# Hot-table selection phase: half-split residual parts, double-buffered id loads, and the dense transpose moved behind the first hot table

A Trainium2 kernel in raw Bass, reviewed for correctness before it was run.

## The reference

~~~python
import numpy as np
import jax
import jax.numpy as jnp
def _softmax(x, axis=-1):
    return jax.nn.softmax(x, axis=axis)
def _gelu(x):
    return jax.nn.gelu(x, approximate=True)
def _silu(x):
    return jax.nn.silu(x)
def _sigmoid(x):
    return jax.nn.sigmoid(x)
def _layernorm(x, axis=-1, eps=1e-05):
    m = jnp.mean(x, axis=axis, keepdims=True)
    v = jnp.var(x, axis=axis, keepdims=True)
    return (x - m) / jnp.sqrt(v + eps)
def _scatter_add(tgt, idx, src, axis=0):
    return tgt.at[idx].add(src)
def _segment_sum(src, seg, n):
    return jax.ops.segment_sum(src, seg, n)
kernel_name = 'mk_dlrm_tower_d1_rec_r8_ad517f'
def setup_inputs(seed: int=0):
    np.random.seed(seed)
    _w = jnp.asarray
    def _rec_inputs():
        import jax
        import jax.numpy as jnp
        _tk = jax.random.key(seed)
        ids = jnp.stack([jax.random.randint(jax.random.fold_in(_tk, 200 + f), (512,), 0, v, jnp.int32) for f, v in enumerate([1000, 12500, 1000, 12500, 1000, 1250, 12500, 12500, 125000, 12500, 12500, 12500, 1250, 1000, 1250, 12500, 1000, 1000, 12500, 1250, 1000, 1000, 1000, 1000, 1000, 1000])], axis=1)
        tbl_0 = 0.05 * jax.random.normal(jax.random.fold_in(_tk, 500 + 0), (1000, 128), jnp.float32)
        tbl_1 = 0.05 * jax.random.normal(jax.random.fold_in(_tk, 500 + 1), (12500, 128), jnp.float32)
        tbl_2 = 0.05 * jax.random.normal(jax.random.fold_in(_tk, 500 + 2), (1000, 128), jnp.float32)
        tbl_3 = 0.05 * jax.random.normal(jax.random.fold_in(_tk, 500 + 3), (12500, 128), jnp.float32)
        tbl_4 = 0.05 * jax.random.normal(jax.random.fold_in(_tk, 500 + 4), (1000, 128), jnp.float32)
        tbl_5 = 0.05 * jax.random.normal(jax.random.fold_in(_tk, 500 + 5), (1250, 128), jnp.float32)
        tbl_6 = 0.05 * jax.random.normal(jax.random.fold_in(_tk, 500 + 6), (12500, 128), jnp.float32)
        tbl_7 = 0.05 * jax.random.normal(jax.random.fold_in(_tk, 500 + 7), (12500, 128), jnp.float32)
        tbl_8 = 0.05 * jax.random.normal(jax.random.fold_in(_tk, 500 + 8), (125000, 128), jnp.float32)
        tbl_9 = 0.05 * jax.random.normal(jax.random.fold_in(_tk, 500 + 9), (12500, 128), jnp.float32)
        tbl_10 = 0.05 * jax.random.normal(jax.random.fold_in(_tk, 500 + 10), (12500, 128), jnp.float32)
        tbl_11 = 0.05 * jax.random.normal(jax.random.fold_in(_tk, 500 + 11), (12500, 128), jnp.float32)
        tbl_12 = 0.05 * jax.random.normal(jax.random.fold_in(_tk, 500 + 12), (1250, 128), jnp.float32)
        tbl_13 = 0.05 * jax.random.normal(jax.random.fold_in(_tk, 500 + 13), (1000, 128), jnp.float32)
        tbl_14 = 0.05 * jax.random.normal(jax.random.fold_in(_tk, 500 + 14), (1250, 128), jnp.float32)
        tbl_15 = 0.05 * jax.random.normal(jax.random.fold_in(_tk, 500 + 15), (12500, 128), jnp.float32)
        tbl_16 = 0.05 * jax.random.normal(jax.random.fold_in(_tk, 500 + 16), (1000, 128), jnp.float32)
        tbl_17 = 0.05 * jax.random.normal(jax.random.fold_in(_tk, 500 + 17), (1000, 128), jnp.float32)
        tbl_18 = 0.05 * jax.random.normal(jax.random.fold_in(_tk, 500 + 18), (12500, 128), jnp.float32)
        tbl_19 = 0.05 * jax.random.normal(jax.random.fold_in(_tk, 500 + 19), (1250, 128), jnp.float32)
        tbl_20 = 0.05 * jax.random.normal(jax.random.fold_in(_tk, 500 + 20), (1000, 128), jnp.float32)
        tbl_21 = 0.05 * jax.random.normal(jax.random.fold_in(_tk, 500 + 21), (1000, 128), jnp.float32)
        tbl_22 = 0.05 * jax.random.normal(jax.random.fold_in(_tk, 500 + 22), (1000, 128), jnp.float32)
        tbl_23 = 0.05 * jax.random.normal(jax.random.fold_in(_tk, 500 + 23), (1000, 128), jnp.float32)
        tbl_24 = 0.05 * jax.random.normal(jax.random.fold_in(_tk, 500 + 24), (1000, 128), jnp.float32)
        tbl_25 = 0.05 * jax.random.normal(jax.random.fold_in(_tk, 500 + 25), (1000, 128), jnp.float32)
        _rk = jax.random.fold_in(_tk, 7)
        r_dense_features = -0.000520686 + 1.00062 * jax.random.normal(jax.random.fold_in(_rk, 101), (512, 128), jnp.float32)
        W_top1 = 0.0405887 * jax.random.normal(jax.random.fold_in(_tk, 801), (607, 512), jnp.float32)
        W_top2 = 0.0441942 * jax.random.normal(jax.random.fold_in(_tk, 802), (512, 256), jnp.float32)
        W_top3 = 0.0625 * jax.random.normal(jax.random.fold_in(_tk, 803), (256, 1), jnp.float32)
        b_top1 = jnp.zeros((512,), jnp.float32)
        b_top2 = jnp.zeros((256,), jnp.float32)
        return (r_dense_features, ids, tbl_0, tbl_1, tbl_2, tbl_3, tbl_4, tbl_5, tbl_6, tbl_7, tbl_8, tbl_9, tbl_10, tbl_11, tbl_12, tbl_13, tbl_14, tbl_15, tbl_16, tbl_17, tbl_18, tbl_19, tbl_20, tbl_21, tbl_22, tbl_23, tbl_24, tbl_25, W_top1, b_top1, W_top2, b_top2, W_top3)
    r_dense_features, ids, tbl_0, tbl_1, tbl_2, tbl_3, tbl_4, tbl_5, tbl_6, tbl_7, tbl_8, tbl_9, tbl_10, tbl_11, tbl_12, tbl_13, tbl_14, tbl_15, tbl_16, tbl_17, tbl_18, tbl_19, tbl_20, tbl_21, tbl_22, tbl_23, tbl_24, tbl_25, W_top1, b_top1, W_top2, b_top2, W_top3 = _rec_inputs()
    def _L0_rec_setup():
        import jax, jax.numpy as jnp
        import numpy as np
        NUM_SPARSE = 26
        EMBED_DIM = 128
        BATCH = 2048
        key = jax.random.key(seed)
        k1, k2 = jax.random.split(key)
        dense_features = jax.random.normal(k1, (BATCH, EMBED_DIM), dtype=jnp.float32)
        sparse_features = jax.random.normal(k2, (BATCH, NUM_SPARSE, EMBED_DIM), dtype=jnp.float32)
        return {'dense_features': dense_features, 'sparse_features': sparse_features}
    _L0_rec_all = _L0_rec_setup()
    _L0_rec_in = {k: v for k, v in _L0_rec_all.items() if k in ()}
    del _L0_rec_all
    return {'r_dense_features': r_dense_features, 'ids': ids, 'tbl_0': tbl_0, 'tbl_1': tbl_1, 'tbl_2': tbl_2, 'tbl_3': tbl_3, 'tbl_4': tbl_4, 'tbl_5': tbl_5, 'tbl_6': tbl_6, 'tbl_7': tbl_7, 'tbl_8': tbl_8, 'tbl_9': tbl_9, 'tbl_10': tbl_10, 'tbl_11': tbl_11, 'tbl_12': tbl_12, 'tbl_13': tbl_13, 'tbl_14': tbl_14, 'tbl_15': tbl_15, 'tbl_16': tbl_16, 'tbl_17': tbl_17, 'tbl_18': tbl_18, 'tbl_19': tbl_19, 'tbl_20': tbl_20, 'tbl_21': tbl_21, 'tbl_22': tbl_22, 'tbl_23': tbl_23, 'tbl_24': tbl_24, 'tbl_25': tbl_25, 'W_top1': W_top1, 'b_top1': b_top1, 'W_top2': W_top2, 'b_top2': b_top2, 'W_top3': W_top3}
def reference(r_dense_features, ids, tbl_0, tbl_1, tbl_2, tbl_3, tbl_4, tbl_5, tbl_6, tbl_7, tbl_8, tbl_9, tbl_10, tbl_11, tbl_12, tbl_13, tbl_14, tbl_15, tbl_16, tbl_17, tbl_18, tbl_19, tbl_20, tbl_21, tbl_22, tbl_23, tbl_24, tbl_25, W_top1, b_top1, W_top2, b_top2, W_top3):
    import jax
    import jax.numpy as jnp
    def _L0_rec_ref(dense_features, sparse_features):
        import jax, jax.numpy as jnp
        import numpy as np
        NUM_SPARSE = 26
        EMBED_DIM = 128
        BATCH = 2048
        F = NUM_SPARSE + 1
        combined = jnp.concatenate([dense_features[:, None, :], sparse_features], axis=1)
        interactions = jnp.einsum('bfd,bgd->bfg', combined, combined)
        iu, ju = jnp.triu_indices(F, k=1)
        interactions_flat = interactions[:, iu, ju]
        return jnp.concatenate([dense_features, interactions_flat], axis=1)
    e = jnp.stack([tbl_0[ids[:, 0]], tbl_1[ids[:, 1]], tbl_2[ids[:, 2]], tbl_3[ids[:, 3]], tbl_4[ids[:, 4]], tbl_5[ids[:, 5]], tbl_6[ids[:, 6]], tbl_7[ids[:, 7]], tbl_8[ids[:, 8]], tbl_9[ids[:, 9]], tbl_10[ids[:, 10]], tbl_11[ids[:, 11]], tbl_12[ids[:, 12]], tbl_13[ids[:, 13]], tbl_14[ids[:, 14]], tbl_15[ids[:, 15]], tbl_16[ids[:, 16]], tbl_17[ids[:, 17]], tbl_18[ids[:, 18]], tbl_19[ids[:, 19]], tbl_20[ids[:, 20]], tbl_21[ids[:, 21]], tbl_22[ids[:, 22]], tbl_23[ids[:, 23]], tbl_24[ids[:, 24]], tbl_25[ids[:, 25]]], axis=1)
    z = _L0_rec_ref(r_dense_features, e)
    z = z.reshape(z.shape[0], -1)
    h = jnp.concatenate([z, r_dense_features], axis=1)
    h = jnp.maximum(h @ W_top1 + b_top1, 0.0)
    h = jnp.maximum(h @ W_top2 + b_top2, 0.0)
    y = h @ W_top3
    return y
_drawn_inputs = setup_inputs
def setup_inputs(seed=0):
    import zlib
    import numpy as np
    out = dict(_drawn_inputs(seed))
    spreads = {'b_top1': (0.0, 0.1), 'b_top2': (0.0, 0.1)}
    factors = {}
    for name, (base, spread) in spreads.items():
        noise = np.random.default_rng([zlib.crc32(name.encode()), seed]).standard_normal(out[name].shape)
        drawn = base * np.exp(spread * noise) if base else spread * noise
        out[name] = jnp.asarray(drawn.astype(out[name].dtype))
    for name, factor in factors.items():
        out[name] = (out[name] * factor).astype(out[name].dtype)
    return out
~~~

## The kernel before

This version passed the check below.

~~~python
from contextlib import ExitStack
import concourse.bass as bass
from concourse import mybir
B = 512
D = 128
VOCAB = [1000, 12500, 1000, 12500, 1000, 1250, 12500, 12500, 125000, 12500, 12500, 12500, 1250, 1000,
         1250, 12500, 1000, 1000, 12500, 1250, 1000, 1000, 1000, 1000, 1000, 1000]
NT = len(VOCAB)
F = NT + 1
P = 128
T = B // P
QS = 32
SLOTS = P // 4
H1, H2 = 512, 256
N1, N2 = H1 // P, H2 // P
WARM = 10
HOT_FROM = [0, 0, 0, 0, 0, 0, 1]
HOT = len(HOT_FROM)
HOT_ROWS = min(VOCAB)
HR = 8
HP = HOT_ROWS // HR
HOT_TABLES = [i for i in range(NT) if VOCAB[i] == HOT_ROWS][:HOT]
TABLES = HOT_TABLES + [i for i in range(NT) if i not in HOT_TABLES]
FEATURES = [0] + [1 + i for i in TABLES]
NG = 6
FIRST_GATHERED = [sum(t >= start for start in HOT_FROM) for t in range(T)]
STARTS = [[first, first + 4, first + 8, first + 12, first + 16, NT - 1, NT] for first in FIRST_GATHERED]
GROUPS = [[range(starts[g], starts[g + 1]) for g in range(NG)] for starts in STARTS]
SHIFTS = (F - 1) // 2
ZROWS = F + SHIFTS
PAIRS = F * SHIFTS
PC = 3
KP = PAIRS // PC
PF = F // PC
WHOLE = [(0, F, 0), (F, ZROWS, 0)]
PIECES, _row = [], 0
for _c in range(PC):
    _end = PF * (_c + 1) + SHIFTS
    PIECES += [(_row, min(F, _end), _row)] * (_row < F) + [(max(F, _row), _end, max(F, _row) - F)] * (_end > F)
    _row = _end
TURNS = [0, 1, 2, 3, 4, 5]
ITEMS = [("dense",)]
for _i in range(HOT):
    ITEMS += [("hot", _i)] + [("group", 0, _g) for _g in range(NG) if TURNS[_g] == _i]
ITEMS += [("group", _t, _g) for _t in range(1, T) for _g in range(NG)]
BANKS, _turned = [], 0
for _item in ITEMS:
    BANKS.append(2 + _item[1] % 2 if _item[0] == "hot" else _turned % 2)
    _turned += _item[0] != "hot"
FILL = [[(0,), (1, 2), (3,), (), (4, 5)]] * (T - 2) + [[(0,), (1,), (2,), (3,), (4, 5)], [()] * 5]
EYE, HOT_ROW, W3, B1, B2 = 0, P, P + HR, P + HR + N2, P + HR + N2 + N1
PACKED = B2 + N2
BY_VECTOR = (1, 2, 5)
def by_vector(item):
    return item[0] == "group" and item[1] > 0 and item[2] in BY_VECTOR
def hot_columns(i):
    return slice(HOT_FROM[i] * P, B)
def copies(n, vector):
    return sum(by_vector(x) == vector for x in ITEMS[: n + 1])
def hot_done(i):
    return ITEMS.index(("hot", i)) + 1
def zs_done(t, c):
    if t < T - 1:
        return len(WHOLE) * (t + 1)
    return len(WHOLE) * t + sum(first < PF * (c + 1) + SHIFTS for first, _, _ in PIECES)
def pair_rows():
    rows = []
    for f in range(F):
        for k in range(1, SHIFTS + 1):
            lo, hi = sorted((FEATURES[f], FEATURES[(f + k) % F]))
            rows.append(D + lo * F - lo * (lo + 1) // 2 + hi - lo - 1)
    return rows
def build(nc, dense, ids, hot_ids, tables, w1, w2, packed, out):
    fp32, bf16, fp16, i32 = mybir.dt.float32, mybir.dt.bfloat16, mybir.dt.float16, mybir.dt.int32
    ALU = mybir.AluOpType
    ACT = mybir.ActivationFunctionType
    with ExitStack() as ctx:
        def sb(name, shape, dt=fp32):
            return ctx.enter_context(nc.sbuf_tensor(name, shape, dt))
        def pb(name, shape):
            return ctx.enter_context(nc.psum_tensor(name, shape, fp32))
        def sem(name):
            return ctx.enter_context(nc.semaphore(name))
        idx = sb("idx", [P, T, NT], i32)
        dense_rows = sb("dense_rows", [P, T, D])
        rows = sb("rows", [P, T, NT - FIRST_GATHERED[0], D])
        xt = sb("xt", [D, T, P, F])
        small = sb("small", [P, PACKED])
        eye = small[:, EYE : EYE + P]
        hot_row = small[0:HP, HOT_ROW : HOT_ROW + HR]
        w3s = small[:, W3 : W3 + N2]
        b1s = small[:, B1 : B1 + N1]
        b2s = small[:, B2 : B2 + N2]
        ids32 = sb("ids32", [HP, HOT, B], i32)
        idb = [sb(f"idb{i}", [HP, B], fp16) for i in range(2)]
        raw = [sb(f"raw{i}", [HP, HR * D]) for i in range(2)]
        rest = sb("rest", [HP, HR * D])
        parts = [sb(f"parts{i}", [HP, 3, HR * D], bf16) for i in range(2)]
        onehot = [sb(f"onehot{i}", [HP, HR, B], bf16) for i in range(2)]
        idle = sb("idle", [P, 512], bf16)
        zs = sb("zs", [P, ZROWS * QS])
        flat = sb("flat", [P, PAIRS])
        pairs = sb("pairs", [KP, PC, P])
        w1s = sb("w1s", [P, 2 + PC, H1])
        w1d = sb("w1d", [P, H1])
        w2s = sb("w2s", [P, N1, H2])
        h1 = sb("h1", [P, N1, P])
        h2 = sb("h2", [P, N2, P])
        y = sb("y", [1, B])
        p_tr = [pb(f"p_tr{i}", [P, 512]) for i in range(2)]
        p_gram = pb("p_gram", [P, SLOTS * QS])
        p_pair = pb("p_pair", [P, 512])
        p_h1 = [pb(f"p_h1{i}", [P, 512]) for i in range(2)]
        p_h2 = pb("p_h2", [P, 512])
        p_h2s = [p_h2[:, 0:P], p_pair[:, 3 * P : 4 * P]]
        p_items = p_tr + p_h1
        p_last_pairs = [p_pair, p_tr[0], p_tr[1]]
        s_ids = sem("s_ids")
        s_first_ids = sem("s_first_ids")
        s_hot_ids = sem("s_hot_ids")
        s_dense = sem("s_dense")
        s_small = sem("s_small")
        s_w1 = sem("s_w1")
        s_w2 = sem("s_w2")
        s_raw = [sem(f"s_raw{i}") for i in range(2)]
        s_rows = [[sem(f"s_rows{t}_{g}") for g in range(NG)] for t in range(T)]
        s_idle = sem("s_idle")
        s_clear = sem("s_clear")
        s_w1d = sem("s_w1d")
        s_idb = sem("s_idb")
        s_hi = sem("s_hi")
        s_rest = sem("s_rest")
        s_mid = sem("s_mid")
        s_lo = sem("s_lo")
        s_onehot = sem("s_onehot")
        s_tr = sem("s_tr")
        s_act = sem("s_act")
        s_dve = sem("s_dve")
        s_gram = sem("s_gram")
        s_zs = sem("s_zs")
        s_flat = sem("s_flat")
        s_pt = sem("s_pt")
        s_pairs = sem("s_pairs")
        s_pairs_dve = sem("s_pairs_dve")
        s_l1 = sem("s_l1")
        s_h1a = sem("s_h1a")
        s_h1b = sem("s_h1b")
        s_l2 = sem("s_l2")
        s_h2a = sem("s_h2a")
        s_h2b = sem("s_h2b")
        s_l3 = sem("s_l3")
        s_y = sem("s_y")
        s_out = sem("s_out")
        block = ctx.enter_context(nc.Block())
        @block.sync
        def _(sp):
            def load_hot(i):
                table = tables[HOT_TABLES[i]].rearrange("(p k) d -> p (k d)", k=HR)
                sp.dma_start(raw[i % 2][:, :], table).then_inc(s_raw[i % 2], 16)
            sp.dma_start(idx[:, :, :], ids.rearrange("(t p) f -> p t f", p=P)).then_inc(s_ids, 16)
            load_hot(0)
            load_hot(1)
            others = hot_ids[1:, :].rearrange("(o i) b -> o i b", o=1).to_broadcast([HP, HOT - 1, B])
            sp.dma_start(ids32[:, 1:, :], others).then_inc(s_hot_ids, 16)
            sp.dma_start(w1s[:, 0:2, :], w1[0 : 2 * D, :].rearrange("(k p) n -> p k n", p=D)).then_inc(s_w1, 16)
            sp.dma_start(w1s[0:KP, 2 : 2 + PC, :], w1[2 * D :, :].rearrange("(c p) n -> p c n", p=KP)).then_inc(s_w1, 16)
            sp.dma_start(w2s[:, :, :], w2.rearrange("(k p) n -> p k n", p=P)).then_inc(s_w2, 16)
            for i in range(2, HOT):
                sp.wait_ge(s_hi, i - 1)
                sp.wait_ge(s_rest, i - 1)
                load_hot(i)
            sp.wait_ge(s_y, T)
            sp.dma_start(out.rearrange("b o -> o b"), y[:, :]).then_inc(s_out, 16)
            sp.wait_ge(s_out, 16)
        @block.gpsimd
        def _(pool):
            pool.wait_ge(s_ids, 16)
            for t in range(T):
                for g in range(NG):
                    for j in GROUPS[t][g]:
                        pool.indirect_dma_start(
                            rows[:, t, j - FIRST_GATHERED[0], :], None, tables[TABLES[j]],
                            bass.IndirectOffsetOnAxis(ap=idx[:, t, j : j + 1], axis=0),
                        ).then_inc(s_rows[t][g], 16)
        def copy_out(copy, n):
            kind, *which = ITEMS[n]
            bank = p_items[BANKS[n]]
            if kind == "group":
                t, g = which
                size, f = len(GROUPS[t][g]), 1 + GROUPS[t][g][0]
                dst = xt[:, t, :, f : f + size].rearrange("d b f -> d f b")
                return copy(dst, bank[:, 0 : size * P].rearrange("d (f b) -> d f b", f=size))
            f, t0 = (1 + which[0], HOT_FROM[which[0]]) if which else (0, 0)
            return copy(xt[:, t0:, :, f], bank[:, t0 * P :].rearrange("d (t b) -> d t b", b=P))
        @block.scalar
        def _(act):
            act.dma_start(ids32[:, 0, :], hot_ids[0:1, :].to_broadcast([HP, B])).then_inc(s_first_ids, 16)
            act.dma_start(small[:, :], packed).then_inc(s_small, 16)
            act.dma_start(dense_rows[:, :, :], dense.rearrange("(t p) d -> p t d", p=P)).then_inc(s_dense, 16)
            def copy_here(item):
                n = ITEMS.index(item)
                if not by_vector(item):
                    act.wait_ge(s_tr, n + 1)
                    copy_out(nc.scalar.copy, n).then_inc(s_act, 1)
            def ids_out(i):
                act.wait_ge(s_hot_ids if i else s_first_ids, 16)
                if i >= 2:
                    act.wait_ge(s_onehot, HR * (i - 1))
                nc.scalar.copy(idb[i % 2][:, hot_columns(i)], ids32[:, i, hot_columns(i)]).then_inc(s_idb, 1)
            def first_part(i):
                act.wait_ge(s_raw[i % 2], 16 * (i // 2 + 1))
                if i >= 2:
                    act.wait_ge(s_tr, hot_done(i - 2))
                nc.scalar.copy(parts[i % 2][:, 0, :], raw[i % 2][:, :]).then_inc(s_hi, 1)
            def second_part(i):
                act.wait_ge(s_rest, i + 1)
                nc.scalar.copy(parts[i % 2][:, 1, :], rest[:, :]).then_inc(s_mid, 1)
            ids_out(0)
            first_part(0)
            copy_here(("dense",))
            second_part(0)
            for i in range(HOT):
                if i + 1 < HOT:
                    first_part(i + 1)
                    ids_out(i + 1)
                    second_part(i + 1)
                copy_here(("hot", i))
                for g in range(NG):
                    if TURNS[g] == i:
                        copy_here(("group", 0, g))
            act.wait_ge(s_small, 16)
            for t in range(T):
                def fill(step):
                    for g in FILL[t][step]:
                        copy_here(("group", t + 1, g))
                def pick(c, end):
                    z = zs[:, :]
                    z = bass.AP(z.tensor, z.offset + QS + c * PF * (QS + 1), [z.ap[0], [QS + 1, (end - c) * PF], [QS, SHIFTS]])
                    act.wait_ge(s_zs, zs_done(t, end - 1))
                    if t:
                        act.wait_ge(s_pt, t)
                    once = flat[:, c * KP : end * KP].rearrange("p (f k) -> p f k", k=SHIFTS)
                    nc.scalar.copy(once, z).then_inc(s_flat, 1)
                fill(0)
                if t < T - 1:
                    pick(0, PC)
                    fill(1)
                    act.wait_ge(s_pt, t + 1)
                    if t:
                        act.wait_ge(s_l1, 2 * t)
                    nc.scalar.copy(pairs[:, :, :], p_pair[0:KP, 0 : PC * P].rearrange("p (c b) -> p c b", c=PC)).then_inc(s_pairs, 1)
                else:
                    def pairs_out(c):
                        act.wait_ge(s_pt, t + c + 1)
                        nc.scalar.copy(pairs[:, c, :], p_last_pairs[c][0:KP, 0:P]).then_inc(s_pairs, 1)
                    act.wait_ge(s_l1, 2 * t)
                    pick(0, 1)
                    pick(1, 2)
                    pairs_out(0)
                    pick(2, 3)
                    pairs_out(2)
                fill(2)
                act.wait_ge(s_l1, 2 * t + 1)
                if t:
                    act.wait_ge(s_l2, 2 * t)
                for n in range(N1 // 2):
                    nc.scalar.activation(h1[:, n, :], p_h1[0][:, n * P : (n + 1) * P], ACT.Relu,
                                         bias=b1s[:, n : n + 1]).then_inc(s_h1a, 1)
                fill(3)
                act.wait_ge(s_l2, 2 * t + 1)
                if t:
                    act.wait_ge(s_l3, t)
                nc.scalar.activation(h2[:, 0, :], p_h2s[0], ACT.Relu, bias=b2s[:, 0:1]).then_inc(s_h2a, 1)
                fill(4)
        @block.vector
        def _(dve):
            nc.vector.memset(idle[:, :], 0.0).then_inc(s_idle, 1)
            dve.wait_ge(s_small, 16)
            def compare(i, ks):
                dve.wait_ge(s_idb, i + 1)
                if i >= 2:
                    dve.wait_ge(s_tr, hot_done(i - 2))
                cols = hot_columns(i)
                for k in ks:
                    nc.vector.tensor_scalar(onehot[i % 2][:, k, cols], idb[i % 2][:, cols], hot_row[:, k : k + 1], None,
                                            ALU.is_equal).then_inc(s_onehot, 1)
            for i in range(HOT):
                if i == HOT // 2:
                    nc.vector.memset(p_gram[:, :], 0.0).then_inc(s_clear, 1)
                    dve.wait_ge(s_w1, 32)
                    nc.vector.tensor_add(w1d[:, :], w1s[:, 0, :], w1s[:, 1, :]).then_inc(s_w1d, 1)
                if i == 0:
                    compare(i, range(HR // 2))
                dve.wait_ge(s_hi, i + 1)
                if i:
                    dve.wait_ge(s_mid, i)
                    dve.wait_ge(s_lo, i)
                nc.vector.tensor_sub(rest[:, :], raw[i % 2][:, :], parts[i % 2][:, 0, :]).then_inc(s_rest, 1)
                compare(i, range(0 if i else HR // 2, HR))
                dve.wait_ge(s_mid, i + 1)
                dve.wait_ge(s_rest, i + 1)
                nc.vector.tensor_sub(parts[i % 2][:, 2, :], rest[:, :], parts[i % 2][:, 1, :]).then_inc(s_lo, 1)
            def results_out(t):
                row = y[:, t * P : (t + 1) * P].rearrange("o (s q) -> o q s", q=4)
                dve.wait_ge(s_l3, t + 1)
                nc.vector.tensor_copy(row, p_h2[0:1, N2 * P : (N2 + 1) * P].rearrange("o (q s) -> o q s", q=4)).then_inc(s_y, 1)
            for t in range(T):
                def fill(step):
                    for g in FILL[t][step]:
                        item = ("group", t + 1, g)
                        n = ITEMS.index(item)
                        if by_vector(item):
                            dve.wait_ge(s_tr, n + 1)
                            copy_out(nc.vector.tensor_copy, n).then_inc(s_dve, 1)
                z = zs[:, :].rearrange("p (g f) -> p g f", f=QS)
                gram = p_gram[:, :].rearrange("p (s g) -> p g s", g=QS)
                dve.wait_ge(s_gram, t + 1)
                if t:
                    dve.wait_ge(s_flat, t)
                for a, b, g in WHOLE if t < T - 1 else PIECES:
                    nc.vector.transpose(z[:, a:b, :], gram[:, g : g + b - a, :]).then_inc(s_zs, 1)
                if t == T - 1:
                    dve.wait_ge(s_pt, t + 2)
                    dve.wait_ge(s_l1, 2 * t)
                    nc.vector.tensor_copy(pairs[:, 1, :], p_last_pairs[1][0:KP, 0:P]).then_inc(s_pairs_dve, 1)
                    results_out(t - 1)
                fill(0)
                fill(1)
                fill(2)
                dve.wait_ge(s_l1, 2 * t + 2)
                if t:
                    dve.wait_ge(s_l2, 2 * t)
                for n in range(N1 // 2, N1):
                    nc.vector.tensor_scalar(h1[:, n, :], p_h1[1][:, (n - 2) * P : (n - 1) * P], b1s[:, n : n + 1], 0.0,
                                            ALU.add, ALU.max).then_inc(s_h1b, 1)
                fill(3)
                dve.wait_ge(s_l2, 2 * t + 2)
                if t:
                    dve.wait_ge(s_l3, t)
                nc.vector.tensor_scalar(h2[:, 1, :], p_h2s[1], b2s[:, 1:2], 0.0, ALU.add, ALU.max).then_inc(s_h2b, 1)
                fill(4)
                if t < T - 2:
                    results_out(t)
            results_out(T - 1)
        @block.tensor
        def _(pe):
            def bank_free(n):
                if BANKS[n] in BANKS[:n]:
                    last = max(m for m in range(n) if BANKS[m] == BANKS[n])
                    vector = by_vector(ITEMS[last])
                    pe.wait_ge(s_dve if vector else s_act, copies(last, vector))
            def features_copied(t):
                n = max(ITEMS.index(("group", t, NG - 1)), *(ITEMS.index(("hot", i)) for i in range(HOT) if HOT_FROM[i] <= t))
                pe.wait_ge(s_act, copies(n, False))
                if copies(n, True):
                    pe.wait_ge(s_dve, copies(n, True))
            def pick_hot(i):
                n = ITEMS.index(("hot", i))
                cols = hot_columns(i)
                bank_free(n)
                for j, made in enumerate((s_hi, s_mid, s_lo)):
                    pe.wait_ge(made, i + 1)
                    for k in range(HR):
                        if j == 0:
                            pe.wait_ge(s_onehot, HR * i + k + 1)
                        last = nc.tensor.matmul(p_items[BANKS[n]][:, cols], parts[i % 2][:, j, k * D : (k + 1) * D], onehot[i % 2][:, k, cols],
                                                start=j == k == 0, stop=j == 2 and k == HR - 1)
                last.then_inc(s_tr, 1)
            def turn_group(t, g):
                n = ITEMS.index(("group", t, g))
                bank_free(n)
                pe.wait_ge(s_rows[t][g], 16 * len(GROUPS[t][g]))
                for m, j in enumerate(GROUPS[t][g]):
                    last = nc.tensor.transpose(p_items[BANKS[n]][:, m * P : (m + 1) * P], rows[:, t, j - FIRST_GATHERED[0], :], eye)
                last.then_inc(s_tr, 1)
            def layer1(t, k, outputs=range(N1)):
                for n in outputs:
                    if k == 0:
                        w, x = w1d[:, n * P : (n + 1) * P], xt[:, t, :, 0].rearrange("d (s q) -> d q s", q=4)
                    else:
                        w, x = w1s[0:KP, 1 + k, n * P : (n + 1) * P], pairs[:, k - 1, :]
                    last = nc.tensor.matmul(p_h1[n // 2][:, n % 2 * P : (n % 2 + 1) * P], w, x, start=k == 0 and n % 2 == 0, stop=k == PC,
                                            skip_group_check=True)
                    if k == PC and n % 2:
                        last.then_inc(s_l1, 1)
            pe.wait_ge(s_idle, 1)
            for _ in range(WARM):
                nc.tensor.matmul(p_h1[0][:, :], idle[:, 0:P], idle[:, :], start=True, stop=True)
            pe.wait_ge(s_small, 16)
            pe.wait_ge(s_dense, 16)
            for t in range(T):
                last = nc.tensor.transpose(p_tr[0][:, t * P : (t + 1) * P], dense_rows[:, t, :], eye)
            last.then_inc(s_tr, 1)
            for i in range(HOT):
                pick_hot(i)
                for g in range(NG):
                    if TURNS[g] == i:
                        turn_group(0, g)
            def turn_pairs(c, bank):
                return nc.tensor.transpose(bank[0:KP, :], flat[:, c * KP : (c + 1) * KP], eye)
            def layer3(t):
                for k, made in enumerate((s_h2a, s_h2b)):
                    pe.wait_ge(made, t + 1)
                    last = nc.tensor.matmul(p_h2[0:1, N2 * P : (N2 + 1) * P], w3s[:, k : k + 1], h2[:, k, :],
                                            start=k == 0, stop=k == N2 - 1)
                last.then_inc(s_l3, 1)
            for t in range(T):
                def fill(step):
                    for g in FILL[t][step]:
                        turn_group(t + 1, g)
                features_copied(t)
                if t:
                    pe.wait_ge(s_zs, zs_done(t - 1, PC - 1))
                else:
                    pe.wait_ge(s_clear, 1)
                for s in range(SLOTS):
                    for q in range(4):
                        x = xt[:, t, 4 * s + q, :]
                        last = nc.tensor.matmul(p_gram[q * QS : q * QS + F, s * QS : s * QS + F], x, x, start=True, stop=True)
                last.then_inc(s_gram, 1)
                if t:
                    pe.wait_ge(s_h1a, 2 * t)
                    pe.wait_ge(s_h1b, 2 * t)
                else:
                    pe.wait_ge(s_w1d, 1)
                    pe.wait_ge(s_act, copies(ITEMS.index(("hot", HOT - 1)), False))
                fill(0)
                layer1(t, 0)
                if t == T - 1:
                    layer3(t - 1)
                fill(1)
                if t:
                    pe.wait_ge(s_pairs, t)
                pe.wait_ge(s_flat, t + 1)
                if t < T - 1:
                    for c in range(PC):
                        last = turn_pairs(c, p_pair[:, c * P : (c + 1) * P])
                    last.then_inc(s_pt, 1)
                    fill(2)
                    pe.wait_ge(s_pairs, t + 1)
                    layer1(t, 1)
                else:
                    turn_pairs(0, p_last_pairs[0][:, 0:P]).then_inc(s_pt, 1)
                    pe.wait_ge(s_flat, t + 2)
                    turn_pairs(1, p_last_pairs[1][:, 0:P]).then_inc(s_pt, 1)
                    pe.wait_ge(s_pairs, t + 1)
                    layer1(t, 1, range(N1 // 2))
                    pe.wait_ge(s_flat, t + 3)
                    turn_pairs(2, p_last_pairs[2][:, 0:P]).then_inc(s_pt, 1)
                    layer1(t, 1, range(N1 // 2, N1))
                for n in range(N1):
                    for c in range(1, PC):
                        if t == T - 1 and n == 0:
                            if c == 1:
                                pe.wait_ge(s_pairs_dve, 1)
                            else:
                                pe.wait_ge(s_pairs, t + c)
                        layer1(t, 1 + c, [n])
                fill(3)
                if t == 0:
                    pe.wait_ge(s_w2, 16)
                else:
                    pe.wait_ge(s_y, t)
                def layer2(k, n):
                    return nc.tensor.matmul(p_h2s[n], w2s[:, k, n * P : (n + 1) * P], h1[:, k, :], start=k == 0, stop=k == N1 - 1)
                for k in range(N1 // 2):
                    pe.wait_ge(s_h1a, 2 * t + k + 1)
                    for n in range(N2):
                        layer2(k, n)
                for n in range(N2):
                    for k in range(N1 // 2, N1):
                        if n == 0:
                            pe.wait_ge(s_h1b, 2 * t + k - 1)
                        last = layer2(k, n)
                    last.then_inc(s_l2, 1)
                fill(4)
                if t < T - 2:
                    layer3(t)
            layer3(T - 1)
def kernel(**inputs):
    import numpy as np
    import concourse.bacc as bacc
    from concourse.bass_utils import run_bass_kernel_spmd as run
    nc = bacc.Bacc("TRN2", target_bir_lowering=False, num_devices=1)
    arrays = {}
    def given(name, a):
        a = np.ascontiguousarray(a)
        arrays[name] = a
        return nc.dram_tensor(name, a.shape, mybir.dt.from_np(a.dtype), kind="ExternalInput").ap()
    w1 = np.asarray(inputs["W_top1"])
    order = list(range(D)) + list(range(w1.shape[0] - D, w1.shape[0])) + pair_rows()
    rows = np.zeros((P, HR), np.float32)
    rows[:HP] = np.arange(HOT_ROWS).reshape(HP, HR)
    by_tile = [np.asarray(inputs[x]).reshape(-1, P).T for x in ("W_top3", "b_top1", "b_top2")]
    packed = np.concatenate([np.eye(P, dtype=np.float32), rows] + by_tile, axis=1)
    args = [
        given("dense", inputs["r_dense_features"]),
        given("ids_", np.asarray(inputs["ids"])[:, TABLES]),
        given("hot_ids", np.asarray(inputs["ids"])[:, HOT_TABLES].T),
        [given(f"table{i}", inputs[f"tbl_{i}"]) for i in range(NT)],
        given("w1", w1[order]),
        given("w2", inputs["W_top2"]),
        given("packed", packed),
        nc.dram_tensor("out", (B, 1), mybir.dt.float32, kind="ExternalOutput").ap(),
    ]
    build(nc, *args)
    return run(nc, [arrays], core_ids=[0]).results[0]["out"]
~~~

## The change

The change shortens the start-up path of the one-hot embedding lookup. Each table's three-way bf16 split is done in two halves, so that PE, ACT and DVE can pass work on sooner. The hot ids are loaded one table at a time into two small buffers on the SP queue, and DVE instead of ACT converts the first set. The dense transpose now follows the first hot table, and item order, warm-up count and semaphore targets are adjusted to match.

~~~diff
--- before.py
+++ after.py
@@ -12,14 +12,15 @@
 QS = 32
 SLOTS = P // 4
 H1, H2 = 512, 256
 N1, N2 = H1 // P, H2 // P
-WARM = 10
+WARM = 11
 HOT_FROM = [0, 0, 0, 0, 0, 0, 1]
 HOT = len(HOT_FROM)
 HOT_ROWS = min(VOCAB)
 HR = 8
 HP = HOT_ROWS // HR
+HALVES = [slice(0, HR // 2), slice(HR // 2, HR)]
 HOT_TABLES = [i for i in range(NT) if VOCAB[i] == HOT_ROWS][:HOT]
 TABLES = HOT_TABLES + [i for i in range(NT) if i not in HOT_TABLES]
 FEATURES = [0] + [1 + i for i in TABLES]
 NG = 6
@@ -38,11 +39,12 @@
     _end = PF * (_c + 1) + SHIFTS
     PIECES += [(_row, min(F, _end), _row)] * (_row < F) + [(max(F, _row), _end, max(F, _row) - F)] * (_end > F)
     _row = _end
 TURNS = [0, 1, 2, 3, 4, 5]
-ITEMS = [("dense",)]
+AFTER_HOT = [[("dense",)] * (_i == 0) + [("group", 0, _g) for _g in range(NG) if TURNS[_g] == _i] for _i in range(HOT)]
+ITEMS = []
 for _i in range(HOT):
-    ITEMS += [("hot", _i)] + [("group", 0, _g) for _g in range(NG) if TURNS[_g] == _i]
+    ITEMS += [("hot", _i)] + AFTER_HOT[_i]
 ITEMS += [("group", _t, _g) for _t in range(1, T) for _g in range(NG)]
 BANKS, _turned = [], 0
 for _item in ITEMS:
     BANKS.append(2 + _item[1] % 2 if _item[0] == "hot" else _turned % 2)
@@ -90,13 +92,13 @@
         hot_row = small[0:HP, HOT_ROW : HOT_ROW + HR]
         w3s = small[:, W3 : W3 + N2]
         b1s = small[:, B1 : B1 + N1]
         b2s = small[:, B2 : B2 + N2]
-        ids32 = sb("ids32", [HP, HOT, B], i32)
+        ids32 = [sb(f"ids32{i}", [HP, B], i32) for i in range(2)]
         idb = [sb(f"idb{i}", [HP, B], fp16) for i in range(2)]
-        raw = [sb(f"raw{i}", [HP, HR * D]) for i in range(2)]
-        rest = sb("rest", [HP, HR * D])
-        parts = [sb(f"parts{i}", [HP, 3, HR * D], bf16) for i in range(2)]
+        raw = [sb(f"raw{i}", [HP, HR, D]) for i in range(2)]
+        rest = sb("rest", [HP, HR, D])
+        parts = [sb(f"parts{i}", [HP, 3, HR, D], bf16) for i in range(2)]
         onehot = [sb(f"onehot{i}", [HP, HR, B], bf16) for i in range(2)]
         idle = sb("idle", [P, 512], bf16)
         zs = sb("zs", [P, ZROWS * QS])
         flat = sb("flat", [P, PAIRS])
@@ -115,10 +117,9 @@
         p_h2s = [p_h2[:, 0:P], p_pair[:, 3 * P : 4 * P]]
         p_items = p_tr + p_h1
         p_last_pairs = [p_pair, p_tr[0], p_tr[1]]
         s_ids = sem("s_ids")
-        s_first_ids = sem("s_first_ids")
-        s_hot_ids = sem("s_hot_ids")
+        s_hot_ids = [sem(f"s_hot_ids{i}") for i in range(2)]
         s_dense = sem("s_dense")
         s_small = sem("s_small")
         s_w1 = sem("s_w1")
         s_w2 = sem("s_w2")
@@ -126,8 +127,9 @@
         s_rows = [[sem(f"s_rows{t}_{g}") for g in range(NG)] for t in range(T)]
         s_idle = sem("s_idle")
         s_clear = sem("s_clear")
         s_w1d = sem("s_w1d")
+        s_idb0 = sem("s_idb0")
         s_idb = sem("s_idb")
         s_hi = sem("s_hi")
         s_rest = sem("s_rest")
         s_mid = sem("s_mid")
@@ -154,21 +156,28 @@
         block = ctx.enter_context(nc.Block())
         @block.sync
         def _(sp):
             def load_hot(i):
-                table = tables[HOT_TABLES[i]].rearrange("(p k) d -> p (k d)", k=HR)
-                sp.dma_start(raw[i % 2][:, :], table).then_inc(s_raw[i % 2], 16)
+                table = tables[HOT_TABLES[i]].rearrange("(p k) d -> p k d", k=HR)
+                sp.dma_start(raw[i % 2][:, :, :], table).then_inc(s_raw[i % 2], 16)
+            def load_ids(i):
+                sp.dma_start(ids32[i % 2][:, :], hot_ids[i : i + 1, :].to_broadcast([HP, B])).then_inc(s_hot_ids[i % 2], 16)
             sp.dma_start(idx[:, :, :], ids.rearrange("(t p) f -> p t f", p=P)).then_inc(s_ids, 16)
+            load_ids(0)
             load_hot(0)
+            load_ids(1)
             load_hot(1)
-            others = hot_ids[1:, :].rearrange("(o i) b -> o i b", o=1).to_broadcast([HP, HOT - 1, B])
-            sp.dma_start(ids32[:, 1:, :], others).then_inc(s_hot_ids, 16)
             sp.dma_start(w1s[:, 0:2, :], w1[0 : 2 * D, :].rearrange("(k p) n -> p k n", p=D)).then_inc(s_w1, 16)
             sp.dma_start(w1s[0:KP, 2 : 2 + PC, :], w1[2 * D :, :].rearrange("(c p) n -> p c n", p=KP)).then_inc(s_w1, 16)
             sp.dma_start(w2s[:, :, :], w2.rearrange("(k p) n -> p k n", p=P)).then_inc(s_w2, 16)
             for i in range(2, HOT):
-                sp.wait_ge(s_hi, i - 1)
-                sp.wait_ge(s_rest, i - 1)
+                if i == 2:
+                    sp.wait_ge(s_idb0, 1)
+                else:
+                    sp.wait_ge(s_idb, i - 2)
+                load_ids(i)
+                sp.wait_ge(s_hi, 2 * (i - 1))
+                sp.wait_ge(s_rest, 2 * (i - 1))
                 load_hot(i)
             sp.wait_ge(s_y, T)
             sp.dma_start(out.rearrange("b o -> o b"), y[:, :]).then_inc(s_out, 16)
             sp.wait_ge(s_out, 16)
@@ -193,42 +202,40 @@
             f, t0 = (1 + which[0], HOT_FROM[which[0]]) if which else (0, 0)
             return copy(xt[:, t0:, :, f], bank[:, t0 * P :].rearrange("d (t b) -> d t b", b=P))
         @block.scalar
         def _(act):
-            act.dma_start(ids32[:, 0, :], hot_ids[0:1, :].to_broadcast([HP, B])).then_inc(s_first_ids, 16)
             act.dma_start(small[:, :], packed).then_inc(s_small, 16)
             act.dma_start(dense_rows[:, :, :], dense.rearrange("(t p) d -> p t d", p=P)).then_inc(s_dense, 16)
             def copy_here(item):
                 n = ITEMS.index(item)
                 if not by_vector(item):
                     act.wait_ge(s_tr, n + 1)
                     copy_out(nc.scalar.copy, n).then_inc(s_act, 1)
             def ids_out(i):
-                act.wait_ge(s_hot_ids if i else s_first_ids, 16)
+                act.wait_ge(s_hot_ids[i % 2], 16 * (i // 2 + 1))
                 if i >= 2:
                     act.wait_ge(s_onehot, HR * (i - 1))
-                nc.scalar.copy(idb[i % 2][:, hot_columns(i)], ids32[:, i, hot_columns(i)]).then_inc(s_idb, 1)
+                nc.scalar.copy(idb[i % 2][:, hot_columns(i)], ids32[i % 2][:, hot_columns(i)]).then_inc(s_idb, 1)
             def first_part(i):
                 act.wait_ge(s_raw[i % 2], 16 * (i // 2 + 1))
                 if i >= 2:
                     act.wait_ge(s_tr, hot_done(i - 2))
-                nc.scalar.copy(parts[i % 2][:, 0, :], raw[i % 2][:, :]).then_inc(s_hi, 1)
+                for half in HALVES:
+                    nc.scalar.copy(parts[i % 2][:, 0, half, :], raw[i % 2][:, half, :]).then_inc(s_hi, 1)
             def second_part(i):
-                act.wait_ge(s_rest, i + 1)
-                nc.scalar.copy(parts[i % 2][:, 1, :], rest[:, :]).then_inc(s_mid, 1)
-            ids_out(0)
+                for h, half in enumerate(HALVES):
+                    act.wait_ge(s_rest, 2 * i + h + 1)
+                    nc.scalar.copy(parts[i % 2][:, 1, half, :], rest[:, half, :]).then_inc(s_mid, 1)
             first_part(0)
-            copy_here(("dense",))
             second_part(0)
             for i in range(HOT):
                 if i + 1 < HOT:
                     first_part(i + 1)
                     ids_out(i + 1)
                     second_part(i + 1)
                 copy_here(("hot", i))
-                for g in range(NG):
-                    if TURNS[g] == i:
-                        copy_here(("group", 0, g))
+                for item in AFTER_HOT[i]:
+                    copy_here(item)
             act.wait_ge(s_small, 16)
             for t in range(T):
                 def fill(step):
                     for g in FILL[t][step]:
@@ -276,31 +283,45 @@
         def _(dve):
             nc.vector.memset(idle[:, :], 0.0).then_inc(s_idle, 1)
             dve.wait_ge(s_small, 16)
             def compare(i, ks):
-                dve.wait_ge(s_idb, i + 1)
+                if i:
+                    dve.wait_ge(s_idb, i)
+                else:
+                    dve.wait_ge(s_idb0, 1)
                 if i >= 2:
                     dve.wait_ge(s_tr, hot_done(i - 2))
                 cols = hot_columns(i)
                 for k in ks:
                     nc.vector.tensor_scalar(onehot[i % 2][:, k, cols], idb[i % 2][:, cols], hot_row[:, k : k + 1], None,
                                             ALU.is_equal).then_inc(s_onehot, 1)
+            def without_first(i, h):
+                dve.wait_ge(s_hi, 2 * i + h + 1)
+                if i:
+                    dve.wait_ge(s_mid, 2 * i)
+                    dve.wait_ge(s_lo, 2 * i)
+                half = HALVES[h]
+                nc.vector.tensor_sub(rest[:, half, :], raw[i % 2][:, half, :], parts[i % 2][:, 0, half, :]).then_inc(s_rest, 1)
+            dve.wait_ge(s_hot_ids[0], 16)
+            nc.vector.tensor_copy(idb[0][:, :], ids32[0][:, :]).then_inc(s_idb0, 1)
             for i in range(HOT):
                 if i == HOT // 2:
                     nc.vector.memset(p_gram[:, :], 0.0).then_inc(s_clear, 1)
                     dve.wait_ge(s_w1, 32)
                     nc.vector.tensor_add(w1d[:, :], w1s[:, 0, :], w1s[:, 1, :]).then_inc(s_w1d, 1)
                 if i == 0:
-                    compare(i, range(HR // 2))
-                dve.wait_ge(s_hi, i + 1)
-                if i:
-                    dve.wait_ge(s_mid, i)
-                    dve.wait_ge(s_lo, i)
-                nc.vector.tensor_sub(rest[:, :], raw[i % 2][:, :], parts[i % 2][:, 0, :]).then_inc(s_rest, 1)
-                compare(i, range(0 if i else HR // 2, HR))
-                dve.wait_ge(s_mid, i + 1)
-                dve.wait_ge(s_rest, i + 1)
-                nc.vector.tensor_sub(parts[i % 2][:, 2, :], rest[:, :], parts[i % 2][:, 1, :]).then_inc(s_lo, 1)
+                    compare(i, range(HR - 2))
+                    without_first(i, 0)
+                    compare(i, range(HR - 2, HR))
+                    without_first(i, 1)
+                else:
+                    without_first(i, 0)
+                    without_first(i, 1)
+                    compare(i, range(HR))
+                for h, half in enumerate(HALVES):
+                    dve.wait_ge(s_mid, 2 * i + h + 1)
+                    dve.wait_ge(s_rest, 2 * i + h + 1)
+                    nc.vector.tensor_sub(parts[i % 2][:, 2, half, :], rest[:, half, :], parts[i % 2][:, 1, half, :]).then_inc(s_lo, 1)
             def results_out(t):
                 row = y[:, t * P : (t + 1) * P].rearrange("o (s q) -> o q s", q=4)
                 dve.wait_ge(s_l3, t + 1)
                 nc.vector.tensor_copy(row, p_h2[0:1, N2 * P : (N2 + 1) * P].rearrange("o (q s) -> o q s", q=4)).then_inc(s_y, 1)
@@ -358,14 +379,20 @@
                 n = ITEMS.index(("hot", i))
                 cols = hot_columns(i)
                 bank_free(n)
                 for j, made in enumerate((s_hi, s_mid, s_lo)):
-                    pe.wait_ge(made, i + 1)
                     for k in range(HR):
+                        if k % (HR // 2) == 0:
+                            pe.wait_ge(made, 2 * i + 1 + k // (HR // 2))
                         if j == 0:
                             pe.wait_ge(s_onehot, HR * i + k + 1)
-                        last = nc.tensor.matmul(p_items[BANKS[n]][:, cols], parts[i % 2][:, j, k * D : (k + 1) * D], onehot[i % 2][:, k, cols],
+                        last = nc.tensor.matmul(p_items[BANKS[n]][:, cols], parts[i % 2][:, j, k, :], onehot[i % 2][:, k, cols],
                                                 start=j == k == 0, stop=j == 2 and k == HR - 1)
+                last.then_inc(s_tr, 1)
+            def turn_dense():
+                pe.wait_ge(s_dense, 16)
+                for t in range(T):
+                    last = nc.tensor.transpose(p_tr[0][:, t * P : (t + 1) * P], dense_rows[:, t, :], eye)
                 last.then_inc(s_tr, 1)
             def turn_group(t, g):
                 n = ITEMS.index(("group", t, g))
                 bank_free(n)
@@ -386,17 +413,15 @@
             pe.wait_ge(s_idle, 1)
             for _ in range(WARM):
                 nc.tensor.matmul(p_h1[0][:, :], idle[:, 0:P], idle[:, :], start=True, stop=True)
             pe.wait_ge(s_small, 16)
-            pe.wait_ge(s_dense, 16)
-            for t in range(T):
-                last = nc.tensor.transpose(p_tr[0][:, t * P : (t + 1) * P], dense_rows[:, t, :], eye)
-            last.then_inc(s_tr, 1)
             for i in range(HOT):
                 pick_hot(i)
-                for g in range(NG):
-                    if TURNS[g] == i:
-                        turn_group(0, g)
+                for kind, *which in AFTER_HOT[i]:
+                    if kind == "dense":
+                        turn_dense()
+                    else:
+                        turn_group(*which)
             def turn_pairs(c, bank):
                 return nc.tensor.transpose(bank[0:KP, :], flat[:, c * KP : (c + 1) * KP], eye)
             def layer3(t):
                 for k, made in enumerate((s_h2a, s_h2b)):
~~~

## The check

The check is the build for the chip, then a run in the instruction-level simulator with its race detector on. The run must end, and the outputs must be finite and agree with the reference within bounds. The ways it can end:

A. it passes
B. a data race: two accesses to the same memory (SBUF, PSUM or DRAM) that nothing orders, a PSUM bank conflict among them
C. a semaphore race: a wait that different increments can meet, or an increment or clear that is not ordered with a wait and can change what the wait sees
D. deadlock or hang: instructions wait on each other for ever, whether the build finds the cycle, the simulator stops, or the run times out
E. NaN or inf turns up in an output or on the way
F. wrong values: finite, but they differ from the reference by more than the check allows
G. a read of memory that was never written or still holds another tile's data, or an access out of bounds
H. the build refuses the kernel: no space, an operand or instruction that the hardware rules do not allow, or a check of the builder such as low-precision accumulation
I. the chip stops the program with an error

## The review, before the run

Indices below follow the new `ITEMS`: hot0=0, dense=1, g(0,0)=2, hot1=3, g(0,1)=4, hot2=5, …, hot5=11, g(0,5)=12, hot6=13.

**Order and banks.** PE runs `pick_hot(i)` and then walks `AFTER_HOT[i]`. ACT copies in the same order, so `s_tr >= n + 1` and `copies(n, False)` still describe the real sequence. Only non-hot items advance `_turned`, so dense keeps bank 0, which matches the fixed `p_tr[0]` in `turn_dense`. That function has no `bank_free`, but dense is bank 0's first user. hot2 waits for `s_act >= 1` (hot0 copied) and g(0,1) for `s_act >= 2` (dense copied). `features_copied(0)` needs 13 ACT copies, which include dense. `layer1(0, 0)` needs 14, so both `p_h1` banks are drained.

**`ids32[2]`.** This is the riskiest reuse.
- `load_ids(2)` waits for `s_idb0 >= 1`, which is DVE's read of `ids32[0]`.
- `load_ids(i)` for i ≥ 3 waits for `s_idb >= i - 2`. `ids_out` starts at 1, so `ids_out(i-2)` is increment number i-2, the reader of the same slot.
- The waits `16 * (i // 2 + 1)` on `s_hot_ids[i % 2]` are 16, 32, 48, 64. Two loads never share a semaphore in flight, because the next load follows the consumer of the previous one.

**`idb`.** DVE writes `idb[0]` once, under `s_idb0`, and `compare(0)` waits on that. Later `compare(i)` waits for `s_idb >= i`. ACT overwrites `idb[i % 2]` only after `s_onehot >= HR * (i - 1)`, when every compare of table i-2 is done. Each of the two semaphores has a single incrementing engine.

**Halves.** Each of `s_hi`, `s_rest`, `s_mid` and `s_lo` gains two per table.
- PE waits for `2 * i + 1 + k // (HR // 2)`: 2i+1 at k=0 and 2i+2 at k=4, for each of the three parts.
- `rest` is overwritten only after `s_mid >= 2 * i` and `s_lo >= 2 * i`, so both halves of table i-1 have been read by ACT and DVE.
- `raw` is reloaded after `s_hi` and `s_rest` reach `2 * (i - 1)`, which is both halves of table i-2.
- `parts[.., 0]` and `parts[.., 1]` are rewritten after `first_part` waits for `hot_done(i - 2)`. `parts[.., 2]` is rewritten after `compare(i)` has made the same wait on DVE.
- `onehot` counts to 8 for table 0 as 6 + 2, in k order. This matches `HR * i + k + 1`.

**Deadlock.** The SP chain is `load_ids(2)`, `load_hot(2)`, `load_ids(3)`, and so on.
- `load_ids(3)` needs `ids_out(1)`, which needs only the initial loads and table 0's residual.
- `ids_out(2)` needs `load_hot(2)` and `load_ids(2)`, both issued earlier.
- ACT's `second_part(0)` waits on DVE's `without_first(0, h)`, which needs `s_hi`, already raised, and compares that need only `s_idb0`.
- `first_part(i+1)` waits on `hot_done(i-1)`, and ACT has already supplied its own two parts of that table.
- For i ≥ 2, DVE's compare waits on `s_idb`, and ACT calls `ids_out(i)` before it blocks in `second_part(i)`. No cycle is found.

**Shapes and dtypes.** `"(p k) d -> p k d"` gives [125, 8, 128], matching `raw`. `parts[:, j, k, :]` is [125, 128], as before. Half slices are [125, 4, 128] on both sides. DVE's int32 to fp16 copy is exact for ids below 1000. The smaller `ids32` frees SBUF. hot6 uses columns 128:512 only, and those are written in `idb`, `onehot` and PSUM.

**Initialisation.** `small` is waited for by DVE before `hot_row` and by PE before `eye`. `s_dense` is waited for inside `turn_dense`. The warm-up matmuls and hot0 share `p_h1[0]` on PE alone, and hot0 begins with `start`.

**Numerics.** The hot matmul order (j, then k) is unchanged, and the split arithmetic is elementwise.

Least trust: the `s_idb` / `s_idb0` split with its shifted counts. It closes for every i from 0 to 6.

A 93%, B 2%, C 1.5%, D 1.5%, E 0.3%, F 0.7%, G 0.5%, H 0.4%, I 0.1%.

Forecast: A.

## The result

The version passed the check.

## Which parts matter

Each of these was run through the same check:

- the change without its part at lines 293 to 398 (from `compare(i, range(HR // 2))`) of the kernel before: was refused by the build ("IndexError: slice (Some(0), Some(128), None) for dimension 2 is out of range [0, 8] for [125, 3, 8, 128] /   line 525, in kernel: build(nc, *args) /   line 364, in build: @block.tensor")

## Why

The version passed: it built, ran to its end with the race detector on, and agreed with the reference. The ordering below is read from the code.

**Half-size counts.** `s_hi`, `s_rest`, `s_mid` and `s_lo` now rise by two per table, and every wait on them was rescaled.
- PE waits for `2 * i + 1 + k // (HR // 2)`, which is 2i+1 at k=0 and 2i+2 at k=4, in each of the three parts.
- `load_hot(i)` waits for `sp.wait_ge(s_hi, 2 * (i - 1))` and the same on `s_rest`. That covers both halves of table i-2, the last one in that `raw` slot.
- `rest` is rewritten after `s_mid` and `s_lo` reach `2 * i`, so ACT and DVE have read both halves of table i-1.
- A target left at `i - 1` in `load_hot(2)` would be met after one half of table 0, and the load could overwrite the half still being read (not run).

**Two id slots.** `load_ids(2)` waits for `s_idb0`, raised by DVE's copy out of `ids32[0]`. For i from 3 to 6 it waits for `s_idb >= i - 2`. `ids_out` now starts at table 1, so `ids_out(j)` is increment j and the wait names the last reader of that slot. A wait of `i - 3` would be one reader short (not run). Each slot has its own DMA semaphore, and the next load into it follows its reader. A wait for 16, 32, 48 or 64 therefore cannot be filled by another load in flight.

**`idb`.** ACT overwrites `idb[0]` for table 2 after `s_onehot >= 8`. Those are all the compares of table 0, which follow DVE's own write.

**No cycle.** On ACT, for i from 3 to 6, `ids_out(i-2)` stands in trip i-3 and `ids_out(i)` in trip i-1. `load_ids(i)` needs the earlier one and feeds the later one. `second_part(i-2)` likewise waits for the `s_rest` count of `load_hot(i)` before ACT reaches `first_part(i)`. On DVE, for i ≥ 1, both `without_first` calls come before `compare(i, range(HR))`, so `second_part(i)` does not depend on that compare.

**Dense moved.** PE, ACT and `ITEMS` take the new order from one list, `AFTER_HOT`. hot0 is `s_tr` 1, dense 2, group (0,0) 3, hot1 4. Dense still draws bank 0, which is the `p_tr[0]` that `turn_dense` writes. The next user of that bank, group (0,1) at index 4, waits for two ACT copies. Had `ITEMS` kept dense first while PE and ACT took the new order, group (0,1) would wait for one ACT copy, which is hot0's, and could overwrite `p_tr[0]` before ACT's dense copy had read it (not run).

**Layout.** `raw`, `rest` and `parts` gained an `HR` axis, and `parts[i % 2][:, j, k, :]` picks the same 128 columns as the old slice. The run without the later DVE and PE part shows this coupling. Its old index `k * D : (k + 1) * D` met the new shape, and the build refused it: "out of range [0, 8] for [125, 3, 8, 128]".

**What is not settled.** That run stopped on shapes, so it says nothing about the semaphore targets. No run changes one count on its own. No run shows whether the `WARM` value, the separate `s_idb0` or the DVE conversion of table 0 is needed for the result.

## On a chip

The pass covers values and ordering in the simulator; whether the halves and the eleventh warm-up matmul save time on a chip is open. The Trainium skill's page "TensorE: Matmul & The Clock Gate" says the array's activity window is free-running, so the moment the clock rises varies from run to run. No chip run is shown.

## The review in hindsight

The forecast was right. The deciding step was counting the renumbered semaphores against their readers: "`ids_out` starts at 1, so `ids_out(i-2)` is increment number i-2, the reader of the same slot", together with the doubled targets for the halves. Rebuilding `ITEMS` with indices closed the moved dense item and its bank.

One gap is real but small. The deadlock paragraph works the SP chain only for `load_ids(3)` and the loads for table 2. The general step is that `load_ids(i)` needs an ACT call from two trips before the call it feeds. Together with the same step for the `s_hi` and `s_rest` waits of `load_hot(i)`, that would have closed the remaining trips of the SP chain explicitly.

## What to carry to other kernels

When a producer's step is split in two, recount every wait on its semaphore, including the waits that guard reuse of the input buffer. When a first trip moves to another engine, renumber the later trips and check which reader each reuse wait names. When a tile gains an axis, check every indexer of it on every engine; here the build refused the version in which the later DVE and PE part was left out. Keep one DMA semaphore per slot in flight, as the Trainium skill's page "DMA: Bandwidth & Descriptors" advises.
